# A change to a kernel

A Trainium2 kernel in raw Bass. Each change is traced through the code before it is run; then its result is given, and at the end why.

## The inputs

From the reference program:

~~~python
kernel_name = 'mk_adj_preln_d4_adj_r2_574c8e'
~~~

The reference program's inputs, by name, type and shape:

~~~text
x: float32 [4096, 128]
adj: float32 [4096, 4096]
L0_gnn_W: float32 [128, 128]
L0_gnn_a: float32 [64]
L1_gnn_W_self: float32 [128, 128]
L1_gnn_W_neigh: float32 [128, 128]
L2_gnn_W_msg: float32 [128, 128]
L2_gnn_b_msg: float32 [128]
L2_gnn_W_ih: float32 [384, 128]
L2_gnn_W_hh: float32 [384, 128]
L2_gnn_b_ih: float32 [384]
L2_gnn_b_hh: float32 [384]
L3_gnn_embed: float32 [128, 128]
L3_gnn_layer: float32 [256, 128]
L3_gnn_embed_bias: float32 [128]
L3_gnn_layer_bias: float32 [128]
~~~

## The kernel

This version passes the check below. Parts that the changes do not touch are left out, as marked.

~~~python
import concourse.bass as bass
from concourse import mybir
from contextlib import ExitStack
P = 128
N = 4096
D = 128
NT = N // P
TG = 4
NG = NT // TG
GW = TG * P
HEADS = 4
HD = D // HEADS
SPLIT = 1024.0
EPS_LN = 1e-5
EPS_BALL = 1e-7
MAX_TANH = 1.0 - 1e-6
SERIES_BELOW = 0.25
WIDE_SPREAD = 8.0
PIECE_T = NT // 2
PIECE = PIECE_T * P
NPIECE = 2 * NT
NBUF = 3
DVE_PART = PIECE // 2
ONE_FP8 = float(0x38)
PIECES_STATS, PIECES_PROJ, PIECES_SPLIT, PIECES_MAIN = 1, 1, 1, 5
HI = D + HEADS + 1
LO = D + HEADS
OPW = HI + LO
CHUNKS = N // GW
TURNS_START, TURNS_ROWS, TURNS_MASK, TURNS_LOGITS, TURNS_OUT, TURNS_OPERAND = 3, 11, 3, 3, 4, 7
TURNS_HEAD = 4 + TURNS_LOGITS * CHUNKS + 5 + TURNS_OUT * CHUNKS + 1
TURNS_TILE = TURNS_MASK * CHUNKS + HEADS * TURNS_HEAD
TURN_ROWS = TURNS_START
TURN_ATTEND = TURN_ROWS + TURNS_ROWS * NT
TURN_OPERAND = TURN_ATTEND + TURNS_TILE * NT
TURN_END = TURN_OPERAND + TURNS_OPERAND * NT
MASKED = 1e9
M_SELF, M_NEIGH, M_MSG, M_HR, M_HZ, M_HN, M_EMB, M_TOP, M_BOT = range(9)
NM = 9
M_IH = NM
N_RAW = (NM + 3) * D
R_EMB, R_LAY = 0, D
R_COL = 2 * D
N_ROWS = R_COL + 8
W_TOP = 4096.0
def build_graph_stack(nc, x_rows, adj_pieces, proj, consts0, matrices, vectors, p1_rows, out_rows):
    fp32, fp16, u8, u32 = mybir.dt.float32, mybir.dt.float16, mybir.dt.uint8, mybir.dt.uint32
    fp8 = mybir.dt.float8e4
    ALU = mybir.AluOpType
    ACT = mybir.ActivationFunctionType
    AX = mybir.AxisListType
    import math
    SCALE = 1.0 / math.sqrt(HD)
    with ExitStack() as ctx:
        def sb(name, shape, dt):
            return ctx.enter_context(nc.sbuf_tensor(name, shape, dt))
        def sem(name):
            return ctx.enter_context(nc.semaphore(name))
# ... lines 59 to 71 left out
        ssh = sb("ssh", [P, NT], fp32)
# ... lines 73 to 87 left out
        def take_words(n):
            at[0] += n
            return region_st[:, at[0] - n:at[0]]
# ... lines 91 to 95 left out
        def work():
            return take_words(GW)
        aT16, msgT, rT, zT, dT, row16, h3T16, z_rows = [work() for _ in range(8)]
# ... lines 99 to 101 left out
        aT16 = aT16.bitcast(fp16).rearrange("p (a n) -> p a n", a=2)
# ... lines 103 to 106 left out
        p1_in = region_st[:, work0 + 2 * GW:work0 + 4 * GW]
        junk = w[:].rearrange("p t h -> p (t h)")
        junk8 = junk.bitcast(u8)
        b3e, b3l = vec[:, R_EMB:R_EMB + D], vec[:, R_LAY:R_LAY + D]
        b_msg = vec[:, R_COL:R_COL + 1]
        b_ih, b_hh = vec[:, R_COL + 1:R_COL + 4], vec[:, R_COL + 4:R_COL + 7]
        def col4(i):
            return scr[:, 4 * i:4 * i + 4]
        def tiles(v):
            return v.rearrange("p (t d) -> p t d", d=D)
        def tile(v, t):
            return v[:, t * D:(t + 1) * D]
        (NRM, CL, LNP, LNM, PP, SER, MASK, AT, KAP) = range(0, 18, 2)
        (NE_Z, NE_H, SSH, SSE, DOT, NE_E, N2, TH, ALF, XY, X2, TT, NUM, DEN, CA, CB, SSZ, SSA, BETA, SSC,
         COEF) = range(18, 39)
        Z_ONLY, H_ONLY, BOTH = (0, 1), (1, 2), (0, 2)
        def pair(i, part):
            return scr[:, 4 * (i + part[0]):4 * (i + part[1])]
        dve_junk = small[:, 80:208].bitcast(u8)
        STEPS_2, STEPS_3 = 59, 49
        y2e, y2l, brz, b_hn = scr[:, 158:159], scr[:, 159:160], scr[:, 160:162], scr[:, 162:163]
        top, w_scale, w_unscale = scr[:, 163:172], scr[:, 172:181], scr[:, 181:190]
        w_unsplit = scr[:, 190:199]
        topall, ih_scale = scr[:, 199:208], scr[:, 208:210]
        mhalf, phalf = small[:, 4:8], small[:, 8:12]
        ext, extall = small[:, 211:220], small[:, 220:229]
        shift = small[:, 28:32]
        rden = small[:, 32:48]
        ones_col = small[:, 48:49]
        odd, wide = small[:, 208:209], small[:, 209:210]
        flag = small[0:1, 210:211].bitcast(mybir.dt.int32)
# ... lines 138 to 147 left out
        a16, gxn, wa_wide = hT[:, 0:GW // 2].bitcast(fp16), hT[:, GW // 2:GW // 2 + D], hT[:, GW // 2 + D:GW]
        acc = ctx.enter_context(nc.psum_tensor("acc", [P, 8, GW], fp32))
        agg = acc[:, 0:2, :]
        bank = [acc[:, i, :] for i in range(8)]
        tr16 = bank[2].bitcast(fp16).rearrange("p (a n) -> p a n", a=2)
        S = {n: sem(n) for n in (
            "x_in", "proj_in", "c0_in", "c1_in", "landed", "conv_v", "conv_s",
            "consts_set", "dve_step", "act_step", "pool_step",
            "ve_ready", "rs_ready", "st_free", "wa_full", "wa_done", "xn0_ready", "tr0_full", "hT0_ready", "xp_full", "xp_read",
            "ext_ready", "extall_ready", "shift_ready", "w_ready", "whi_ready", "wlo_ready", "y_ready", "hi0_ready", "op0_ready",
            "acc_full", "acc_read", "xnew_ready", "hi_ready", "hs_ready",
            "top_ready", "topall_ready", "w16_ready", "odd_ready", "odd_sum", "flag_ready", "turn", "gen_in",
            "pre_tr", "pre_hT", "agg_full", "aThi_ready", "aT_ready", "l1_self", "l1_neigh",
            "msg_full", "msg_ready", "gates_full", "rz_ready", "t_ready", "n_ready", "u_ready", "uT_full",
            "relu_ready", "row16hi_ready", "row16_ready", "ssh_ready", "x3_ready", "h3_tr", "h3T_ready", "emb_full", "top_full", "p1_ready", "p1_out", "p1_in",
            "nrmh_ready", "nrme_ready", "nrmz_ready", "sqe_ready", "sqz_ready", "ln_in", "ln_out", "th_in", "th_out",
            "z_ready", "coef_ready", "zs_ready", "bhi_ready", "norms_full", "ssa_ready", "ssc_ready", "p2_full", "v_ready",
            "x4_ready", "out_done")}
        landing = [sem(f"landing{b}") for b in range(NBUF)]
        block = ctx.enter_context(nc.Block())
        def tile_of(g, t):
            return bass.ds(g * TG + t, 1)
        def group_of(g):
            return bass.ds(g * TG, TG)
        class Steps:
            def __init__(self, eng, s):
                self.eng, self.s, self.base, self.g, self.per, self.k = eng, s, 0, 0, 0, 0
            def loop(self, g, per):
                self.g, self.per, self.k = g, per, 0
            def end(self, trips):
                assert self.k == self.per, (self.k, self.per)
                self.base += trips * self.per
                self.g, self.per, self.k = 0, 0, 0
            def step(self, ins):
                ins.then_inc(self.s, 1)
                self.k += 1
                if not self.per:
                    self.base, self.k = self.base + 1, 0
            def settle(self):
                self.eng.wait_ge(self.s, self.base + self.g * self.per + self.k)
            def link(self, ins):
                self.step(ins)
                self.settle()
        @block.sync
        def _(sp):
# ... lines 193 to 199 left out
            def relay_and_refill(r, n_of, b):
                nxt = (b + 1) % NBUF
                sp.wait_ge(landing[nxt], 16 * r + (32 if nxt == 0 else 16))
                sp.sem_inc(S["landed"], 1)
                sp.wait_ge(S["conv_v"], n_of + 1)
                sp.wait_ge(S["conv_s"], n_of + 1)
                sp.dma_start(stage[:, b, :], adj_pieces[bass.ds(n_of + NBUF, 1)].rearrange("a p n -> p (a n)")
                             if not isinstance(n_of, int) else adj_pieces[n_of + NBUF]).then_inc(landing[b], 16)
            rounds = (NPIECE - NBUF) // NBUF
            with sp.Fori(0, rounds) as r:
# ... lines 210 to 236 left out
            with sp.Fori(0, NG) as g:
                sp.wait_ge(S["p1_ready"], g + 1)
                sp.dma_start(p1_rows[:, group_of(g), :], tiles(p1_sb)).then_inc(S["p1_out"], 16)
            sp.wait_ge(S["p1_out"], 16 * NG + 16)
            sp.wait_ge(S["uT_full"], NG)
            def fetch_p1(g):
                buf = p1_in[:, bass.ds(g % 2 * GW, GW)] if not isinstance(g, int) else p1_in[:, g % 2 * GW:(g % 2 + 1) * GW]
                sp.dma_start(tiles(buf), p1_rows[:, group_of(g), :]).then_inc(S["p1_in"], 16)
            def store(g):
                sp.wait_ge(S["x4_ready"], g + 1)
                sp.dma_start(out_rows[:, group_of(g), :], x[:, group_of(g), :]).then_inc(S["out_done"], 16)
            fetch_p1(0)
            sp.wait_ge(S["p1_in"], 16)
            fetch_p1(1)
            with sp.Fori(0, NG - 2) as g:
                store(g)
                sp.wait_ge(S["p1_in"], g * 16 + 32)
                fetch_p1(g + 2)
            store(NG - 2)
# ... lines 256 to 258 left out
        def _(dve):
            v = nc.vector
            me = Steps(dve, S["dve_step"])
            def copy(dst, src):
                return v.tensor_scalar(dst, src, 1.0, None, ALU.mult)
            def convert(n):
                dve.wait_ge(S["landed"], n + 1)
                adj_flat = adj[:].rearrange("p i j n -> p (i j n)")
                src = region_st[:, bass.ds((n % NBUF) * PIECE, DVE_PART)]
                v.tensor_scalar(adj_flat[:, bass.ds(n * PIECE, DVE_PART)], src, ONE_FP8, None, ALU.mult).then_inc(S["conv_v"], 1)
            def anchor():
                v.memset(small[:, 50:51], 0.0)
            def statistics(g):
                anchor()
                for t in range(TG):
                    me.step(v.bn_stats(st[:, t, :], x[:, tile_of(g, t), :].rearrange("p a d -> p (a d)")))
                me.settle()
                anchor()
                for t in range(TG):
                    me.step(v.bn_aggr(mv[:, t, :], st[:, t, :]))
                me.settle()
                me.step(copy(mean[:, group_of(g)].rearrange("p (t a) -> p t a", a=1), mv[:, :, 0:1]))
                v.tensor_scalar(rs[:, group_of(g)].rearrange("p (t a) -> p t a", a=1), mv[:, :, 1:2], EPS_LN,
                                1.0 / SPLIT ** 2, ALU.add, ALU.mult).then_inc(S["ve_ready"], 1)
            def normalised(g, dst, steps=True):
                for t in range(TG):
                    last = v.tensor_scalar(dst(t), x[:, tile_of(g, t), :].rearrange("p a d -> p (a d)"),
                                           mean[:, tile_of(g, t)],
                                           rs[:, tile_of(g, t)], ALU.subtract, ALU.mult)
                    if steps and t < TG - 1:
                        me.step(last)
                return last
# ... lines 291 to 309 left out
            def early_rows(g):
                normalised(g, lambda t: xn_early[:, bass.ds(g % 2, 1), t, :].rearrange("p a d -> p (a d)")
                           if not isinstance(g, int) else xn_early[:, g % 2, t, :], steps=False).then_inc(S["xn0_ready"], 1)
# ... lines 313 to 368 left out
            def operand(g, count, xnew, hs):
                dve.wait_ge(S["rs_ready"], g + NG + count + 1)
                normalised(g, lambda t: xnew[:, t, :]).then_inc(S["xnew_ready"], 1)
                dve.wait_ge(S["hi_ready"], g + count + 1)
                dve.wait_ge(S["xnew_ready"], g + count + 1)
                v.scalar_tensor_tensor(hs[:, group_of(g), 1, :], xnew, 0.0, hs[:, group_of(g), 0, :],
                                       ALU.max, ALU.subtract).then_inc(S["hs_ready"], 1)
                dve.wait_ge(S["hs_ready"], g + count + 1)
# ... lines 377 to 383 left out
                def row_of(v3, i):
                    return v3[:, bass.ds(i, 1), :].rearrange("p a d -> p (a d)")
                def tile_statistics(i, at, scale):
                    dve.wait_ge(turn, at)
                    anchor()
                    v.bn_stats(gst, row_of(x, i)).then_inc(turn, 1)
                    dve.wait_ge(turn, at + 1)
                    anchor()
                    v.bn_aggr(gmv, gst).then_inc(turn, 1)
                    dve.wait_ge(turn, at + 2)
                    v.tensor_scalar(grs, gmv[:, 1:2], EPS_LN, scale, ALU.add, ALU.mult).then_inc(turn, 1)
                    dve.wait_ge(turn, at + 4)
                    v.tensor_scalar(gxn, row_of(x, i), gmv[:, 0:1], grs, ALU.subtract, ALU.mult).then_inc(turn, 1)
# ... lines 397 to 499 left out
            def low_aggregate(g, count):
                dve.wait_ge(S["aThi_ready"], g + count + 1)
                src = agg[:, bass.ds((g + count) % 2, 1), :].rearrange("p a n -> p (a n)")
                v.scalar_tensor_tensor(aT16[:, 1, :], src, 1.0 / SPLIT, aT16[:, 0, :], ALU.mult,
                                       ALU.subtract).then_inc(S["aT_ready"], 1)
# ... lines 505 to 518 left out
            C = col4
            def artanh_start(part):
                nrm, (clipped, floored) = pair(NE_Z, part), (pair(CL, part), pair(NRM, part))
                me.step(v.tensor_scalar(floored, nrm, EPS_BALL, None, ALU.max))
                v.tensor_scalar(clipped, nrm, EPS_BALL, MAX_TANH, ALU.max, ALU.min).then_inc(S["ln_in"], 1)
            def artanh_series(part, count):
                clipped, square, series = pair(CL, part), pair(PP, part), pair(SER, part)
                dve.wait_ge(S["ln_in"], count)
                me.link(v.tensor_tensor(square, clipped, clipped, ALU.mult))
                me.step(v.reciprocal(pair(KAP, part), pair(NRM, part)))
                me.link(v.tensor_scalar(series, square, 1.0 / 11, None, ALU.mult))
                for k in (9, 7, 5, 3):
                    me.link(v.scalar_tensor_tensor(series, series, 1.0 / k, square, ALU.add, ALU.mult))
                me.step(v.scalar_tensor_tensor(series, series, 1.0, clipped, ALU.add, ALU.mult))
                me.step(v.tensor_scalar(pair(MASK, part), clipped, SERIES_BELOW, None, ALU.is_lt))
            def artanh_finish(part, count):
                series, at = pair(SER, part), pair(AT, part)
                dve.wait_ge(S["ln_out"], count)
                me.link(v.tensor_tensor(at, pair(LNP, part), pair(LNM, part), ALU.subtract))
                me.link(v.scalar_tensor_tensor(series, at, -0.5, series, ALU.mult, ALU.add))
                me.link(v.tensor_tensor(series, series, pair(MASK, part), ALU.mult))
                me.link(v.scalar_tensor_tensor(at, at, 0.5, series, ALU.mult, ALU.add))
                me.link(v.tensor_tensor(pair(KAP, part), at, pair(KAP, part), ALU.mult))
            def dots(e_tiles, bias, scale):
                for t in range(TG):
                    me.step(v.tensor_tensor_reduce(out=tile(dve_junk, t), in0=e_tiles(t), in1=bias, scale=scale,
                                                   scalar=0.0, op0=ALU.mult, op1=ALU.add, accum_out=C(DOT)[:, t:t + 1]))
            def exp_argument(kappa):
                me.link(v.tensor_tensor(C(N2), C(NE_E), kappa, ALU.mult))
                v.tensor_scalar(C(N2), C(N2), EPS_BALL, None, ALU.max).then_inc(S["th_in"], 1)
            def sum_coefficients(kappa, th_count, y2):
                dve.wait_ge(S["th_in"], th_count)
                me.link(v.reciprocal(C(ALF), C(N2)))
                me.link(v.tensor_tensor(C(ALF), C(ALF), kappa, ALU.mult))
                dve.wait_ge(S["th_out"], th_count)
                me.link(v.tensor_tensor(C(ALF), C(ALF), C(TH), ALU.mult))
                me.step(v.tensor_tensor(C(XY), C(ALF), C(DOT), ALU.mult))
                me.link(v.tensor_tensor(C(X2), C(ALF), C(ALF), ALU.mult))
                me.step(v.tensor_scalar(C(TT), C(XY), 2.0, 1.0, ALU.mult, ALU.add))
                me.link(v.tensor_tensor(C(X2), C(X2), C(SSE), ALU.mult))
                me.step(v.scalar_tensor_tensor(C(NUM), C(TT), y2, C(ALF), ALU.add, ALU.mult))
                me.step(v.scalar_tensor_tensor(C(DEN), C(X2), y2, C(TT), ALU.mult, ALU.add))
                me.link(v.tensor_scalar(C(CB), C(X2), -1.0, 1.0, ALU.mult, ALU.add))
                me.link(v.tensor_scalar(C(DEN), C(DEN), EPS_BALL, None, ALU.max))
                me.link(v.reciprocal(C(DEN), C(DEN)))
                me.step(v.tensor_tensor(C(CA), C(NUM), C(DEN), ALU.mult))
                me.link(v.tensor_tensor(C(CB), C(CB), C(DEN), ALU.mult))
            def ball_rows(e_tiles, bias):
                for t in range(TG):
                    me.step(v.tensor_scalar(tile(z_rows, t), e_tiles(t), C(CA)[:, t:t + 1], None, ALU.mult))
                me.settle()
                for t in range(TG):
                    last = v.scalar_tensor_tensor(tile(z_rows, t), bias, C(CB)[:, t:t + 1], tile(z_rows, t), ALU.mult, ALU.add)
                    if t < TG - 1:
                        me.step(last)
                last.then_inc(S["z_ready"], 1)
            def layer2(a, b, c):
                A, B, E = a is not None, b is not None, c is not None
                if A:
                    low_aggregate(a, NG)
                if B:
                    dve.wait_ge(S["rs_ready"], b + 3 * NG + 1)
                    normalised(b, lambda t: tile(dT, t)).then_inc(S["xnew_ready"], 1)
                if E:
                    ball_rows(lambda t: tile(bank[3], t), b3e)
                if B:
                    dve.wait_ge(S["row16hi_ready"], b + 1)
                    v.scalar_tensor_tensor(row16[:, 1, :, :], tiles(dT), 0.0, row16[:, 0, :, :], ALU.max,
                                           ALU.subtract).then_inc(S["row16_ready"], 1)
                part = BOTH if B and E else H_ONLY if B else Z_ONLY
                count = b + 1 if B else NG + 1
                if E:
                    dve.wait_ge(S["nrmz_ready"], c + 1)
                if B:
                    dve.wait_ge(S["nrmh_ready"], b + 1)
                if B or E:
                    artanh_start(part)
                if B:
                    me.step(copy(ssh[:, group_of(b)], C(SSH)))
                if B or E:
                    artanh_series(part, count)
                if A:
                    me.step(v.tensor_tensor(dT, hT16[:, 0, :], hT16[:, 1, :], ALU.add))
                    dve.wait_ge(S["gates_full"], a + 1)
                    dve.wait_ge(S["rz_ready"], a + 1)
                    me.link(v.scalar_tensor_tensor(rT, bank[7], b_hn, rT, ALU.add, ALU.mult))
                    v.scalar_tensor_tensor(rT, rT, w_unsplit[:, M_HN:M_HN + 1], bank[6], ALU.mult,
                                           ALU.add).then_inc(S["t_ready"], 1)
                    dve.wait_ge(S["n_ready"], a + 1)
                    me.link(v.scalar_tensor_tensor(dT, dT, 1.0 / SPLIT, rT, ALU.mult, ALU.subtract))
                    me.link(v.tensor_tensor(zT, zT, dT, ALU.mult))
                    v.tensor_tensor(zT, zT, rT, ALU.add).then_inc(S["u_ready"], 1)
                if B or E:
                    artanh_finish(part, count)
                if E:
                    v.tensor_scalar(C(COEF), pair(KAP, Z_ONLY), SPLIT, None, ALU.mult).then_inc(S["coef_ready"], 1)
                if B:
                    dve.wait_ge(S["sqe_ready"], b + 1)
                    dots(lambda t: tile(bank[3], t), b3e, w_unsplit[:, M_EMB:M_EMB + 1])
                    dve.wait_ge(S["nrme_ready"], b + 1)
                    exp_argument(pair(KAP, H_ONLY))
                if A:
                    dve.wait_ge(S["uT_full"], a + 1)
                    v.tensor_tensor(x[:, group_of(a), :], x[:, group_of(a), :], tiles(bank[7]), ALU.add).then_inc(S["x3_ready"], 1)
                    dve.wait_ge(S["x3_ready"], a + 1)
                    statistics(a)
                if E:
                    dve.wait_ge(S["bhi_ready"], c + 1)
                    v.tensor_tensor(hs_a[:, group_of(c), 1, :], tiles(z_rows), hs_a[:, group_of(c), 0, :],
                                    ALU.subtract).then_inc(S["hs_ready"], 1)
                if B:
                    sum_coefficients(pair(KAP, H_ONLY), b + 1, y2e)
                    me.link(v.tensor_scalar(C(CA), C(CA), w_unsplit[:, M_EMB:M_EMB + 1], None, ALU.mult))
                if E:
                    dve.wait_ge(S["hs_ready"], c + 2 * NG + 1)
            layer2(0, None, None)
            layer2(1, 0, None)
            with dve.Fori(2, NG) as g:
                me.loop(g - 2, STEPS_2)
                layer2(g, g - 1, g - 2)
            me.end(NG - 2)
            layer2(None, NG - 1, NG - 2)
            layer2(None, None, NG - 1)
            with dve.Fori(0, NG) as g:
                me.loop(g, STEPS_3)
                low_aggregate(g, 2 * NG)
                dve.wait_ge(S["norms_full"], g + 1)
                copy(C(SSA), bank[5][:, 0:TG]).then_inc(S["ssa_ready"], 1)
                dve.wait_ge(S["nrmh_ready"], g + NG + 1)
                v.tensor_scalar(C(N2), C(NE_H), EPS_BALL, None, ALU.max).then_inc(S["th_in"], 1)
                dve.wait_ge(S["th_in"], g * 2 + NG + 1)
                me.link(v.reciprocal(C(BETA), C(N2)))
                dve.wait_ge(S["th_out"], g * 2 + NG + 1)
                me.link(v.tensor_tensor(C(BETA), C(BETA), C(TH), ALU.mult))
                me.step(v.tensor_scalar(C(COEF), C(BETA), w_unscale[:, M_BOT:M_BOT + 1], None, ALU.mult))
                me.link(v.tensor_tensor(C(SSC), C(BETA), C(BETA), ALU.mult))
                me.link(v.tensor_tensor(C(SSC), C(SSC), C(SSA), ALU.mult))
                v.tensor_tensor(C(SSC), C(SSC), ssh[:, group_of(g)], ALU.add).then_inc(S["ssc_ready"], 1)
                dve.wait_ge(S["p1_in"], g * 16 + 16)
                dve.wait_ge(S["p2_full"], g + 1)
                def vrow(t):
                    return tile(dT, t)
                for t in range(TG):
                    last = v.scalar_tensor_tensor(vrow(t), tile(bank[3], t), C(COEF)[:, t:t + 1],
                                                  p1_in[:, bass.ds(g % 2 * GW + t * D, D)], ALU.mult, ALU.add)
                    if t < TG - 1:
                        me.step(last)
                last.then_inc(S["v_ready"], 1)
                dve.wait_ge(S["nrmz_ready"], g + NG + 1)
                artanh_start(Z_ONLY)
                artanh_series(Z_ONLY, g + NG + 2)
                artanh_finish(Z_ONLY, g + NG + 2)
                dve.wait_ge(S["v_ready"], g + 1)
                dots(vrow, b3l, 1.0)
                dve.wait_ge(S["nrme_ready"], g + NG + 1)
                exp_argument(pair(KAP, Z_ONLY))
                sum_coefficients(pair(KAP, Z_ONLY), g * 2 + NG + 2, y2l)
                ball_rows(vrow, b3l)
                dve.wait_ge(S["z_ready"], g + NG + 1)
                v.tensor_tensor(x[:, group_of(g), :], x[:, group_of(g), :], tiles(z_rows), ALU.add).then_inc(S["x4_ready"], 1)
                dve.wait_ge(S["x4_ready"], g + 1)
            me.end(NG)
        @block.gpsimd
        def _(pool):
            q = nc.gpsimd
            def power(dst, src, half):
                return q.tensor_tensor(dst, src, half, ALU.pow)
            pool.wait_ge(S["consts_set"], 1)
            def inverse_deviation(g, count):
                pool.wait_ge(S["ve_ready"], g + count + 1)
                power(rs[:, group_of(g)], rs[:, group_of(g)], mhalf).then_inc(S["rs_ready"], 1)
            with pool.Fori(0, NG) as g:
                inverse_deviation(g, 0)
            pool.wait_ge(S["ext_ready"], 1)
            q.partition_all_reduce(extall, ext, P, bass.bass_isa.ReduceOp.max).then_inc(S["extall_ready"], 1)
            with pool.Fori(0, NG) as g:
                inverse_deviation(g, NG)
            pool.wait_ge(S["flag_ready"], 1)
            general = pool.value_load(flag, min_val=0, max_val=1)
            with pool.If(general > 0):
                for first, per in ((TURN_ROWS, TURNS_ROWS), (TURN_OPERAND, TURNS_OPERAND)):
                    with pool.Fori(0, NT) as i:
                        pool.wait_ge(S["turn"], i * per + (first + 3))
                        power(grs, grs, mhalf[:, 0:1]).then_inc(S["turn"], 1)
                pool.wait_ge(S["turn"], TURN_END + 1)
            pool.wait_ge(S["top_ready"], 1)
            q.partition_all_reduce(topall, top, P, bass.bass_isa.ReduceOp.max).then_inc(S["topall_ready"], 1)
            with pool.Fori(0, NG) as g:
                inverse_deviation(g, 2 * NG)
            def norm_h(g):
                pool.wait_ge(S["ssh_ready"], g + 1)
                power(col4(NE_H), col4(SSH), phalf).then_inc(S["nrmh_ready"], 1)
            def norm_e(g, count):
                pool.wait_ge(S["sqe_ready"], g + count + 1)
                power(col4(NE_E), col4(SSE), phalf).then_inc(S["nrme_ready"], 1)
            def norm_z(g):
                pool.wait_ge(S["sqz_ready"], g + 1)
                power(col4(NE_Z), col4(SSZ), phalf).then_inc(S["nrmz_ready"], 1)
            inverse_deviation(0, 3 * NG)
            with pool.Fori(1, NG) as g:
                norm_h(g - 1)
                norm_e(g - 1, 0)
                inverse_deviation(g, 3 * NG)
                norm_z(g - 1)
            norm_h(NG - 1)
            norm_e(NG - 1, 0)
            norm_z(NG - 1)
            with pool.Fori(0, NG) as g:
                pool.wait_ge(S["ssa_ready"], g + 1)
                power(col4(NE_H), col4(SSA), phalf).then_inc(S["nrmh_ready"], 1)
                pool.wait_ge(S["ssc_ready"], g + 1)
                power(col4(NE_Z), col4(SSC), phalf).then_inc(S["nrmz_ready"], 1)
                norm_e(g, NG)
        @block.scalar
        def _(act):
            a = nc.scalar
            def convert(n):
                act.wait_ge(S["landed"], n + 1)
                adj_flat = adj[:].rearrange("p i j n -> p (i j n)")
                a.activation(adj_flat[:, bass.ds(n * PIECE + DVE_PART, PIECE - DVE_PART)],
                             region_st[:, bass.ds((n % NBUF) * PIECE + DVE_PART, PIECE - DVE_PART)], ACT.Copy,
                             scale=ONE_FP8).then_inc(S["conv_s"], 1)
            def relu_rows_T(g):
                act.wait_ge(S["tr0_full"], g + 1)
                dst = hT_early[:, bass.ds(g % 2, 1), :].rearrange("p a n -> p (a n)") if not isinstance(g, int) else hT_early[:, g % 2, :]
                a.activation(dst, bank[4], ACT.Relu, scale=1.0 / SPLIT).then_inc(S["hT0_ready"], 1)
            def projections(g):
                act.wait_ge(S["xp_full"], g + 1)
                for half in range(2):
                    b = bank[5 + half][:, 0:2 * (D + HEADS)].rearrange("p (t c) -> p t c", c=D + HEADS)
                    a.activation(xp[:, bass.ds(g * TG + 2 * half, 2), :], b[:, :, 0:D], ACT.Copy)
                    last = a.activation(w[:, bass.ds(g * TG + 2 * half, 2), :], b[:, :, D:D + HEADS], ACT.Copy)
                last.then_inc(S["xp_read"], 1)
# ... lines 752 to 761 left out
            for h in range(HEADS):
                wh = w[:, :, h:h + 1].rearrange("p t a -> p (t a)")
                a.activation(wh, wh, ACT.Exp, bias=shift[:, h:h + 1], scale=SCALE).then_inc(S["w_ready"], 1)
            act.wait_ge(S["w_ready"], HEADS)
            a.copy(op0[:, :, D:D + HEADS], w[:]).then_inc(S["whi_ready"], 1)
            n0 = NG * (PIECES_STATS + PIECES_PROJ)
            with act.Fori(0, NG) as g:
                act.wait_ge(S["y_ready"], g + 1)
                a.copy(op0[:, group_of(g), 0:D], xp[:, group_of(g), :]).then_inc(S["hi0_ready"], 1)
                convert(g + n0)
            def high_part(g, cnt, src, hs, func):
                act.wait_ge(S["xnew_ready"], g + cnt + 1)
                a.activation(hs[:, group_of(g), 0, :], src, func).then_inc(S["hi_ready"], 1)
            n1 = n0 + NG * PIECES_SPLIT
            with act.Fori(0, NG) as g:
                for i in range(PIECES_MAIN):
                    convert(g * PIECES_MAIN + (n1 + i))
                high_part(g, 0, xn, hs_a, ACT.Relu)
            def own_rows_T(g, cnt):
                act.wait_ge(S["pre_tr"], g + cnt + 1)
                a.activation(hT16, tr16, ACT.Copy).then_inc(S["pre_hT"], 1)
            def high_aggregate(g, cnt, square):
                act.wait_ge(S["agg_full"], g + cnt + 1)
                src = agg[:, bass.ds((g + cnt) % 2, 1), :].rearrange("p a n -> p (a n)")
                if square:
                    a.activation(msgT, src, ACT.Square, scale=1.0 / SPLIT)
                a.activation(aT16[:, 0, :], src, ACT.Copy, scale=1.0 / SPLIT).then_inc(S["aThi_ready"], 1)
            def square_sums(src, sums, scale=1.0):
                for t in range(TG):
                    last = a.activation(tile(junk8, t), src(t), ACT.Square, scale=scale, accum_out=sums[:, t:t + 1])
                return last
            def logarithms(part, n):
                act.wait_ge(S["ln_in"], n)
                a.activation(pair(LNP, part), pair(CL, part), ACT.Ln, bias=1.0)
                a.activation(pair(LNM, part), pair(CL, part), ACT.Ln, bias=1.0, scale=-1.0).then_inc(S["ln_out"], 1)
            def tanh_of(n):
                act.wait_ge(S["th_in"], n)
                a.activation(col4(TH), col4(N2), ACT.Tanh).then_inc(S["th_out"], 1)
            act.wait_ge(S["flag_ready"], 1)
            general = act.value_load(flag, min_val=0, max_val=1)
            with act.If(general > 0):
                with act.Fori(0, NT) as i:
# ... lines 804 to 812 left out
            def layer2(s, b, c):
                A, B, E = s is not None, b is not None, c is not None
                if A:
                    if not (isinstance(s, int) and s == 0):
                        act.wait_ge(S["u_ready"], s)
                    own_rows_T(s, NG)
                    high_aggregate(s, NG, False)
                if B:
                    act.wait_ge(S["xnew_ready"], b + 2 * NG + 1)
                    a.activation(row16[:, 0, :, :], tiles(dT), ACT.Relu).then_inc(S["row16hi_ready"], 1)
                if A:
                    act.wait_ge(S["msg_full"], s + 1)
                    a.activation(msgT, bank[6], ACT.Relu, bias=b_msg, scale=w_unscale[:, M_MSG:M_MSG + 1]).then_inc(S["msg_ready"], 1)
                if E:
                    act.wait_ge(S["z_ready"], c + 1)
                    square_sums(lambda t: tile(z_rows, t), col4(SSZ)).then_inc(S["sqz_ready"], 1)
                if B:
                    act.wait_ge(S["row16_ready"], b + 1)
                    a.activation(dT, dT, ACT.Relu).then_inc(S["relu_ready"], 1)
                    act.wait_ge(S["relu_ready"], b + 1)
                    square_sums(lambda t: tile(dT, t), col4(SSH), 1.0 / SPLIT).then_inc(S["ssh_ready"], 1)
                if A:
                    act.wait_ge(S["gates_full"], s + 1)
                    a.activation(rT, bank[4], ACT.Sigmoid, bias=brz[:, 0:1], scale=w_unsplit[:, M_HR:M_HR + 1])
                    a.activation(zT, bank[5], ACT.Sigmoid, bias=brz[:, 1:2], scale=w_unsplit[:, M_HZ:M_HZ + 1]).then_inc(S["rz_ready"], 1)
                if B:
                    act.wait_ge(S["h3_tr"], b + 1)
                    a.activation(h3T16, tr16, ACT.Copy).then_inc(S["h3T_ready"], 1)
                if A:
                    act.wait_ge(S["t_ready"], s + 1)
                    a.activation(rT, rT, ACT.Tanh, bias=b_ih[:, 2:3]).then_inc(S["n_ready"], 1)
                if B or E:
                    logarithms(BOTH if B and E else H_ONLY if B else Z_ONLY, b + 1 if B else NG + 1)
                if B:
                    act.wait_ge(S["emb_full"], b + 1)
                    square_sums(lambda t: tile(bank[3], t), col4(SSE), w_unsplit[:, M_EMB:M_EMB + 1]).then_inc(S["sqe_ready"], 1)
                    act.wait_ge(S["top_full"], b + 1)
                    act.wait_ge(S["p1_out"], b * 16 + 16)
                    a.activation(p1_sb, bank[4], ACT.Copy, scale=w_unsplit[:, M_TOP:M_TOP + 1]).then_inc(S["p1_ready"], 1)
                    tanh_of(b + 1)
                if E:
                    act.wait_ge(S["coef_ready"], c + 1)
                    act.wait_ge(S["sqz_ready"], c + 1)
                    for t in range(TG):
                        r = tile(z_rows, t)
                        last = a.activation(r, r, ACT.Copy, scale=col4(COEF)[:, t:t + 1])
                    last.then_inc(S["zs_ready"], 1)
                    act.wait_ge(S["zs_ready"], c + 1)
                    a.activation(hs_a[:, group_of(c), 0, :], tiles(z_rows), ACT.Copy).then_inc(S["bhi_ready"], 1)
            act.wait_ge(S["w16_ready"], 1)
            layer2(0, None, None)
            layer2(1, 0, None)
            with act.Fori(2, NG) as g:
                layer2(g, g - 1, g - 2)
            layer2(None, NG - 1, NG - 2)
            layer2(None, None, NG - 1)
            with act.Fori(0, NG) as g:
                high_aggregate(g, 2 * NG, True)
                tanh_of(g * 2 + NG + 1)
                act.wait_ge(S["v_ready"], g + 1)
                square_sums(lambda t: tile(dT, t), col4(SSE)).then_inc(S["sqe_ready"], 1)
                logarithms(Z_ONLY, g + NG + 2)
                tanh_of(g * 2 + NG + 2)
        @block.tensor
        def _(pe):
            mm = nc.tensor.matmul
            adj8 = adj[:].bitcast(fp8)
            def transposes(src, dst):
                for t in range(TG):
                    last = nc.tensor.transpose(dst[:, t * D:(t + 1) * D], src(t), ident[:])
                return last
            def per_tile(srcT, weights, dst):
                for t in range(TG):
                    last = mm(dst[:, t * D:(t + 1) * D], srcT[:, t * D:(t + 1) * D], weights, start=True, stop=True)
                return last
            pe.wait_ge(S["proj_in"], 16)
            mm(bank[4][:, 0:HEADS], pw[:, D:2 * D], pw[:, 2 * D:2 * D + HEADS], start=True, stop=True).then_inc(S["wa_full"], 1)
            pe.wait_ge(S["wa_done"], 1)
            pe.wait_ge(S["c0_in"], 16)
            for g in range(NG):
                pe.wait_ge(S["xn0_ready"], g + 1)
                transposes(lambda t: xn_early[:, g % 2, t, :], bank[4]).then_inc(S["tr0_full"], 1)
                pe.wait_ge(S["hT0_ready"], g + 1)
                if g:
# ... lines 897 to 903 left out
            for it in range(NT):
# ... lines 905 to 914 left out
                last.then_inc(S["acc_full"], 1)
            def split_transposes(src):
                for part in range(2):
                    for t in range(TG):
                        last = nc.tensor.transpose(tr16[:, part, t * D:(t + 1) * D], src(part, t), ident16[:])
                return last
            def rows_times(srcT, m, dst):
                for t in range(TG):
                    for part, other in ((0, 0), (0, 1), (1, 0)):
                        last = mm(tile(dst, t), srcT[:, part, t * D:(t + 1) * D], w16[:, other, m, :],
                                  start=(part + other == 0), stop=(part == 1))
                return last
            def matrix_times(m, srcT, dst, stop=True):
                for other, part in ((0, 0), (0, 1), (1, 0)):
                    last = mm(dst, w16[:, other, m, :], srcT[:, part, :], start=(part + other == 0), stop=(stop and other == 1))
                return last
            def own_transposes(s):
                c = s % NG
                if s == 0:
                    pe.wait_ge(S["w16_ready"], 1)
                hs = hs_a if s < NG else hs_b
                split_transposes(lambda part, t: hs[:, c * TG + t, part, :]).then_inc(S["pre_tr"], 1)
            def own_self(s):
                pe.wait_ge(S["pre_hT"], s + 1)
                if s:
                    pe.wait_ge(S["xnew_ready"], s + NG)
                else:
                    pe.wait_ge(S["w16_ready"], 1)
                rows_times(hT16, M_SELF, bank[4]).then_inc(S["l1_self"], 1)
            def neighbours(s):
                pe.wait_ge(S["aT_ready"], s + 1)
                rows_times(aT16, M_NEIGH, bank[3]).then_inc(S["l1_neigh"], 1)
            def hidden_gates(s):
                pe.wait_ge(S["pre_hT"], s + 1)
# ... lines 949 to 958 left out
            def message(s):
                pe.wait_ge(S["aT_ready"], s + 1)
                if s > NG:
                    pe.wait_ge(S["t_ready"], s - NG)
                matrix_times(M_MSG, aT16, bank[6]).then_inc(S["msg_full"], 1)
            def message_gates(s):
                pe.wait_ge(S["msg_ready"], s - NG + 1)
                mm(bank[4], tile(w_ih, 0), msgT, start=False, stop=True)
                mm(bank[5], tile(w_ih, 1), msgT, start=False, stop=True)
                mm(bank[6], tile(w_ih, 2), msgT, start=True, stop=True).then_inc(S["gates_full"], 1)
            def update_back(s):
                pe.wait_ge(S["u_ready"], s - NG + 1)
                for t in range(TG):
                    last = nc.tensor.transpose(tile(bank[7], t), tile(zT, t), ident[:])
                last.then_inc(S["uT_full"], 1)
            def new_transposes(s):
                pe.wait_ge(S["row16_ready"], s - NG + 1)
                split_transposes(lambda part, t: row16[:, part, t, :]).then_inc(S["h3_tr"], 1)
            def embed(s):
                pe.wait_ge(S["h3T_ready"], s - NG + 1)
                if s > NG:
                    pe.wait_ge(S["z_ready"], s - NG)
                rows_times(h3T16, M_EMB, bank[3]).then_inc(S["emb_full"], 1)
            def own_part(s):
                if s > NG:
                    pe.wait_ge(S["p1_ready"], s - NG)
                if s + 1 < 2 * NG:
                    pe.wait_ge(S["rz_ready"], s - NG + 2)
                rows_times(h3T16, M_TOP, bank[4]).then_inc(S["top_full"], 1)
            def norms(s):
                pe.wait_ge(S["aT_ready"], s + 1)
                for t in range(TG):
                    last = mm(bank[5][:, t:t + 1], tile(msgT, t), ones_col, start=True, stop=True)
                last.then_inc(S["norms_full"], 1)
            def bottom(s):
                if s == 2 * NG:
                    pe.wait_ge(S["z_ready"], NG)
                rows_times(aT16, M_BOT, bank[3]).then_inc(S["p2_full"], 1)
            own = {1: {44: own_transposes, 56: own_self}, 2: {62: own_transposes}, 3: {}}
            after = {1: {8: neighbours},
                     2: {1: hidden_gates, 6: message, 11: message_gates},
                     3: {6: norms, 9: bottom}}
            late = {15: new_transposes, 26: embed, 32: own_part}
            back = {44: update_back}
            final = {36: update_back, 45: new_transposes, 46: embed, 47: own_part}
            pe.wait_ge(S["acc_read"], NG)
            pe.wait_ge(S["odd_ready"], 1)
            mm(bank[0][0:1, 0:1], odd, ones_col, start=True, stop=True).then_inc(S["odd_sum"], 1)
            pe.wait_ge(S["flag_ready"], 1)
            general = pe.value_load(flag, min_val=0, max_val=1)
            with pe.If(general > 0):
                turn = S["turn"]
                pe.wait_ge(turn, 1)
                mm(bank[0][:, 0:2 * HEADS], gw[:, D:2 * D], gw[:, 2 * D:2 * D + 2 * HEADS], start=True, stop=True).then_inc(turn, 1)
                with pe.Fori(0, NT) as i:
                    at = i * TURNS_ROWS + TURN_ROWS
                    pe.wait_ge(turn, at + 6)
                    nc.tensor.transpose(bank[0][:, 0:D], gxn, ident[:]).then_inc(turn, 1)
                    pe.wait_ge(turn, at + 9)
                    mm(bank[1][:, 0:D], tile(pT, 0), gw[:, 0:D], start=True, stop=True).then_inc(turn, 1)
                with pe.Fori(0, NT) as i:
                    at = i * TURNS_TILE + TURN_ATTEND
# ... lines 1021 to 1025 left out
                    for h in range(HEADS):
                        k = CHUNKS * TURNS_MASK + h * TURNS_HEAD
                        pe.wait_ge(turn, at + (k + 2))
                        mm(bank[1][:, 0:1], tile(pT, 0), wa[:, HEADS + h:HEADS + h + 1],
                           start=True, stop=True).then_inc(turn, 1)
                        for c in range(CHUNKS):
                            pe.wait_ge(turn, at + (k + 4 + c * TURNS_LOGITS))
                            mm(bank[2], wa_wide, hT_all[:, c * GW:(c + 1) * GW], start=True, stop=True).then_inc(turn, 1)
                        k += 4 + CHUNKS * TURNS_LOGITS + 5
                        for c in range(CHUNKS):
                            pe.wait_ge(turn, at + (k + c * TURNS_OUT))
                            transposes(lambda t: logits[:, (c * TG + t) * P:(c * TG + t + 1) * P], bank[3]).then_inc(turn, 1)
                            pe.wait_ge(turn, at + (k + c * TURNS_OUT + 2))
                            for t in range(TG):
# ... lines 1040 to 1043 left out
            for s in range(3 * NG):
                layer, c = s // NG + 1, s % NG
                hs = hs_b if layer == 2 else hs_a
                if s >= 2:
                    pe.wait_ge(S["aT_ready"], s - 1)
                dst = agg[:, s % 2, :].rearrange("p (a b) -> p a b", a=TG)
                for k in range(2 * NT):
# ... lines 1051 to 1068 left out
def kernel(**inputs):
# ... lines 1070 to 1094 left out
    args = [nc.dram_tensor(k, a.shape, _mybir.dt.from_np(a.dtype), kind="ExternalInput").ap() for k, a in arrays.items()]
    p1 = nc.dram_tensor("p1_rows", (P, NT, D), _mybir.dt.float32, kind="Internal").ap()
    out = nc.dram_tensor("out_rows", (P, NT, D), _mybir.dt.float32, kind="ExternalOutput").ap()
# ... lines 1098 to 1101 left out
~~~

## The check

Each version is built for the chip and then run in the instruction-level simulator with its race detector on. The run must end, and the outputs must be finite and agree with the reference within bounds. A version can fail by a data race, a semaphore race, a deadlock, NaN or inf, wrong values, a read of memory that it has not written, or a refusal by the build. The simulator fills memory that was never written with NaN and refuses most reads of bytes that still belong to an earlier tile.

## Change 1, to the kernel above

~~~diff
--- before.py
+++ after.py
@@ -119,6 +119,7 @@
         (NRM, CL, LNP, LNM, PP, SER, MASK, AT, KAP) = range(0, 18, 2)
         (NE_Z, NE_H, SSH, SSE, DOT, NE_E, N2, TH, ALF, XY, X2, TT, NUM, DEN, CA, CB, SSZ, SSA, BETA, SSC,
          COEF) = range(18, 39)
+        N2A, THA = 53, 54
         Z_ONLY, H_ONLY, BOTH = (0, 1), (1, 2), (0, 2)
         def pair(i, part):
             return scr[:, 4 * (i + part[0]):4 * (i + part[1])]
@@ -160,7 +161,7 @@
             "pre_tr", "pre_hT", "agg_full", "aThi_ready", "aT_ready", "l1_self", "l1_neigh",
             "msg_full", "msg_ready", "gates_full", "rz_ready", "t_ready", "n_ready", "u_ready", "uT_full",
             "relu_ready", "row16hi_ready", "row16_ready", "ssh_ready", "x3_ready", "h3_tr", "h3T_ready", "emb_full", "top_full", "p1_ready", "p1_out", "p1_in",
-            "nrmh_ready", "nrme_ready", "nrmz_ready", "sqe_ready", "sqz_ready", "ln_in", "ln_out", "th_in", "th_out",
+            "nrmh_ready", "nrme_ready", "nrmz_ready", "sqe_ready", "sqz_ready", "ln_in", "ln_out", "th_in", "th_out", "tha_in", "tha_out", "asq_ready",
             "z_ready", "coef_ready", "zs_ready", "bhi_ready", "norms_full", "ssa_ready", "ssc_ready", "p2_full", "v_ready",
             "x4_ready", "out_done")}
         landing = [sem(f"landing{b}") for b in range(NBUF)]
@@ -639,45 +640,61 @@
             me.end(NG - 2)
             layer2(None, NG - 1, NG - 2)
             layer2(None, None, NG - 1)
-            with dve.Fori(0, NG) as g:
-                me.loop(g, STEPS_3)
-                low_aggregate(g, 2 * NG)
-                dve.wait_ge(S["norms_full"], g + 1)
-                copy(C(SSA), bank[5][:, 0:TG]).then_inc(S["ssa_ready"], 1)
-                dve.wait_ge(S["nrmh_ready"], g + NG + 1)
-                v.tensor_scalar(C(N2), C(NE_H), EPS_BALL, None, ALU.max).then_inc(S["th_in"], 1)
-                dve.wait_ge(S["th_in"], g * 2 + NG + 1)
-                me.link(v.reciprocal(C(BETA), C(N2)))
-                dve.wait_ge(S["th_out"], g * 2 + NG + 1)
-                me.link(v.tensor_tensor(C(BETA), C(BETA), C(TH), ALU.mult))
-                me.step(v.tensor_scalar(C(COEF), C(BETA), w_unscale[:, M_BOT:M_BOT + 1], None, ALU.mult))
-                me.link(v.tensor_tensor(C(SSC), C(BETA), C(BETA), ALU.mult))
-                me.link(v.tensor_tensor(C(SSC), C(SSC), C(SSA), ALU.mult))
-                v.tensor_tensor(C(SSC), C(SSC), ssh[:, group_of(g)], ALU.add).then_inc(S["ssc_ready"], 1)
-                dve.wait_ge(S["p1_in"], g * 16 + 16)
-                dve.wait_ge(S["p2_full"], g + 1)
+            def layer3(a, b):
+                A, B = a is not None, b is not None
                 def vrow(t):
                     return tile(dT, t)
-                for t in range(TG):
-                    last = v.scalar_tensor_tensor(vrow(t), tile(bank[3], t), C(COEF)[:, t:t + 1],
-                                                  p1_in[:, bass.ds(g % 2 * GW + t * D, D)], ALU.mult, ALU.add)
-                    if t < TG - 1:
-                        me.step(last)
-                last.then_inc(S["v_ready"], 1)
-                dve.wait_ge(S["nrmz_ready"], g + NG + 1)
-                artanh_start(Z_ONLY)
-                artanh_series(Z_ONLY, g + NG + 2)
-                artanh_finish(Z_ONLY, g + NG + 2)
-                dve.wait_ge(S["v_ready"], g + 1)
-                dots(vrow, b3l, 1.0)
-                dve.wait_ge(S["nrme_ready"], g + NG + 1)
-                exp_argument(pair(KAP, Z_ONLY))
-                sum_coefficients(pair(KAP, Z_ONLY), g * 2 + NG + 2, y2l)
-                ball_rows(vrow, b3l)
-                dve.wait_ge(S["z_ready"], g + NG + 1)
-                v.tensor_tensor(x[:, group_of(g), :], x[:, group_of(g), :], tiles(z_rows), ALU.add).then_inc(S["x4_ready"], 1)
-                dve.wait_ge(S["x4_ready"], g + 1)
-            me.end(NG)
+                if A:
+                    low_aggregate(a, 2 * NG)
+                if B:
+                    dve.wait_ge(S["nrmz_ready"], b + NG + 1)
+                    artanh_start(Z_ONLY)
+                    artanh_series(Z_ONLY, b + NG + 2)
+                if A:
+                    dve.wait_ge(S["norms_full"], a + 1)
+                    copy(C(SSA), bank[5][:, 0:TG]).then_inc(S["ssa_ready"], 1)
+                if B:
+                    dots(vrow, b3l, 1.0)
+                    artanh_finish(Z_ONLY, b + NG + 2)
+                    dve.wait_ge(S["nrme_ready"], b + NG + 1)
+                    exp_argument(pair(KAP, Z_ONLY))
+                if A:
+                    dve.wait_ge(S["nrmh_ready"], a + NG + 1)
+                    v.tensor_scalar(C(N2A), C(NE_H), EPS_BALL, None, ALU.max).then_inc(S["tha_in"], 1)
+                if B:
+                    sum_coefficients(pair(KAP, Z_ONLY), b + NG + 1, y2l)
+                if A:
+                    dve.wait_ge(S["tha_in"], a + 1)
+                    me.link(v.reciprocal(C(BETA), C(N2A)))
+                    dve.wait_ge(S["tha_out"], a + 1)
+                    me.link(v.tensor_tensor(C(BETA), C(BETA), C(THA), ALU.mult))
+                    me.step(v.tensor_scalar(C(COEF), C(BETA), w_unscale[:, M_BOT:M_BOT + 1], None, ALU.mult))
+                    me.link(v.tensor_tensor(C(SSC), C(BETA), C(BETA), ALU.mult))
+                    me.link(v.tensor_tensor(C(SSC), C(SSC), C(SSA), ALU.mult))
+                    v.tensor_tensor(C(SSC), C(SSC), ssh[:, group_of(a)], ALU.add).then_inc(S["ssc_ready"], 1)
+                if B:
+                    ball_rows(vrow, b3l)
+                    dve.wait_ge(S["z_ready"], b + NG + 1)
+                    v.tensor_tensor(x[:, group_of(b), :], x[:, group_of(b), :], tiles(z_rows), ALU.add).then_inc(S["x4_ready"], 1)
+                if A:
+                    dve.wait_ge(S["p1_in"], a * 16 + 16)
+                    dve.wait_ge(S["p2_full"], a + 1)
+                    for t in range(TG):
+                        p1_t = p1_in[:, bass.ds(a % 2 * GW + t * D, D)] if not isinstance(a, int) else \
+                            p1_in[:, a % 2 * GW + t * D:a % 2 * GW + (t + 1) * D]
+                        last = v.scalar_tensor_tensor(vrow(t), tile(bank[3], t), C(COEF)[:, t:t + 1], p1_t, ALU.mult, ALU.add)
+                        if t < TG - 1:
+                            me.step(last)
+                    last.then_inc(S["v_ready"], 1)
+                    dve.wait_ge(S["v_ready"], a + 1)
+                if B:
+                    dve.wait_ge(S["x4_ready"], b + 1)
+            layer3(0, None)
+            with dve.Fori(1, NG) as g:
+                me.loop(g - 1, STEPS_3)
+                layer3(g, g - 1)
+            me.end(NG - 1)
+            layer3(None, NG - 1)
         @block.gpsimd
         def _(pool):
             q = nc.gpsimd
@@ -723,12 +740,16 @@
             norm_h(NG - 1)
             norm_e(NG - 1, 0)
             norm_z(NG - 1)
-            with pool.Fori(0, NG) as g:
+            def norms_3(g):
                 pool.wait_ge(S["ssa_ready"], g + 1)
                 power(col4(NE_H), col4(SSA), phalf).then_inc(S["nrmh_ready"], 1)
                 pool.wait_ge(S["ssc_ready"], g + 1)
                 power(col4(NE_Z), col4(SSC), phalf).then_inc(S["nrmz_ready"], 1)
-                norm_e(g, NG)
+            norms_3(0)
+            with pool.Fori(1, NG) as g:
+                norm_e(g - 1, NG)
+                norms_3(g)
+            norm_e(NG - 1, NG)
         @block.scalar
         def _(act):
             a = nc.scalar
@@ -783,9 +804,9 @@
             def high_aggregate(g, cnt, square):
                 act.wait_ge(S["agg_full"], g + cnt + 1)
                 src = agg[:, bass.ds((g + cnt) % 2, 1), :].rearrange("p a n -> p (a n)")
+                a.activation(aT16[:, 0, :], src, ACT.Copy, scale=1.0 / SPLIT).then_inc(S["aThi_ready"], 1)
                 if square:
-                    a.activation(msgT, src, ACT.Square, scale=1.0 / SPLIT)
-                a.activation(aT16[:, 0, :], src, ACT.Copy, scale=1.0 / SPLIT).then_inc(S["aThi_ready"], 1)
+                    a.activation(msgT, src, ACT.Square, scale=1.0 / SPLIT).then_inc(S["asq_ready"], 1)
             def square_sums(src, sums, scale=1.0):
                 for t in range(TG):
                     last = a.activation(tile(junk8, t), src(t), ACT.Square, scale=scale, accum_out=sums[:, t:t + 1])
@@ -866,13 +887,22 @@
                 layer2(g, g - 1, g - 2)
             layer2(None, NG - 1, NG - 2)
             layer2(None, None, NG - 1)
-            with act.Fori(0, NG) as g:
-                high_aggregate(g, 2 * NG, True)
-                tanh_of(g * 2 + NG + 1)
-                act.wait_ge(S["v_ready"], g + 1)
-                square_sums(lambda t: tile(dT, t), col4(SSE)).then_inc(S["sqe_ready"], 1)
-                logarithms(Z_ONLY, g + NG + 2)
-                tanh_of(g * 2 + NG + 2)
+            def layer3(c, b):
+                A, B = c is not None, b is not None
+                if A:
+                    high_aggregate(c, 2 * NG, True)
+                if B:
+                    act.wait_ge(S["v_ready"], b + 1)
+                    square_sums(lambda t: tile(dT, t), col4(SSE)).then_inc(S["sqe_ready"], 1)
+                    logarithms(Z_ONLY, b + NG + 2)
+                    tanh_of(b + NG + 1)
+                if A:
+                    act.wait_ge(S["tha_in"], c + 1)
+                    a.activation(col4(THA), col4(N2A), ACT.Tanh).then_inc(S["tha_out"], 1)
+            layer3(0, None)
+            with act.Fori(1, NG) as g:
+                layer3(g, g - 1)
+            layer3(None, NG - 1)
         @block.tensor
         def _(pe):
             mm = nc.tensor.matmul
@@ -986,18 +1016,19 @@
                     pe.wait_ge(S["rz_ready"], s - NG + 2)
                 rows_times(h3T16, M_TOP, bank[4]).then_inc(S["top_full"], 1)
             def norms(s):
-                pe.wait_ge(S["aT_ready"], s + 1)
+                pe.wait_ge(S["asq_ready"], s - 2 * NG + 1)
                 for t in range(TG):
                     last = mm(bank[5][:, t:t + 1], tile(msgT, t), ones_col, start=True, stop=True)
                 last.then_inc(S["norms_full"], 1)
             def bottom(s):
+                pe.wait_ge(S["aT_ready"], s + 1)
                 if s == 2 * NG:
                     pe.wait_ge(S["z_ready"], NG)
                 rows_times(aT16, M_BOT, bank[3]).then_inc(S["p2_full"], 1)
             own = {1: {44: own_transposes, 56: own_self}, 2: {62: own_transposes}, 3: {}}
             after = {1: {8: neighbours},
                      2: {1: hidden_gates, 6: message, 11: message_gates},
-                     3: {6: norms, 9: bottom}}
+                     3: {5: norms, 9: bottom}}
             late = {15: new_transposes, 26: embed, 32: own_part}
             back = {44: update_back}
             final = {36: update_back, 45: new_transposes, 46: embed, 47: own_part}
~~~

### Trace

1. The diff, hunk by hunk.
- Hunk 1: new names `N2A, THA = 53, 54`, columns of `scr` through `col4`.
- Hunk 2: semaphores `tha_in`, `tha_out`, `asq_ready`.
- Hunk 3: the DVE layer-3 loop becomes `layer3(a, b)`, with prologue, `Fori(1, NG)` and epilogue; it touches `dT`, `z_rows`, bank[3], bank[5], `p1_in`, `x` and the small columns.
- Hunk 4: Pool `norms_3(0)`, then `norm_e(g-1)`, `norms_3(g)`, then `norm_e(7)`.
- Hunk 5: in `high_aggregate` the Copy into `aT16` now precedes the Square into `msgT`; the Square increments `asq_ready`. Both read `agg` (banks 0 and 1).
- Hunk 6: ScalarE `layer3(c, b)`.
- Hunk 7: `norms` waits on `asq_ready`, `bottom` on `aT_ready`; `norms` moves to k=5.

2. New columns. `col4(53)` is `scr[:, 212:216]`, `col4(54)` is `216:220`. The highest printed use is `ih_scale = scr[:, 208:210]`. The allocation of `scr` lies in the lines left out, so the bound cannot be checked. DVE writes N2A before `tha_in`, ScalarE writes THA after `tha_in` and before `tha_out`; both first reads follow writes.

3. Step count. NG = 8. Part A: BETA link, link, step, link, link = 5, vrow steps 3, total 8. Part B: artanh_start 1, artanh_series 9, dots 4, artanh_finish 5, exp_argument 1, sum_coefficients 13, ball_rows 4+3 = 7, total 40. That gives 48 against `STEPS_3 = 49`. Recount of sum_coefficients: ALF three links (3), XY, X2, TT, X2 (7), NUM, DEN, CB (10), DEN max, reciprocal (12), CA, CB (14). So B = 41 and the total is 49; the assert in `end` holds. Prologue and epilogue run with `per` 0 and advance `base` directly.

4. Counters. `th_in` stands at 8 after layer 2; layer 3 now adds one per b, so `b + NG + 1` is 9 for b=0 and 16 for b=7, the same on DVE and in `tanh_of`. `ln_in` stands at 9, b=0 makes 10 = `b + NG + 2`. `asq_ready` for s=16 needs 1, for s=23 needs 8. `nrmh_ready`, `nrmz_ready`, `nrme_ready` each gain one per group from 8, from Pool only.

5. Can trip g=1 (a=1, b=0) deadlock? DVE: `aThi_ready` 18 from ScalarE's first instruction; `nrmz_ready` 9 from `norms_3(0)`, fed by the prologue. ScalarE waits `v_ready` 1 (prologue), increments `sqe_ready` 9, Pool `norm_e(0)` follows. `ln_in` 10 is raised before DVE waits for `norms_full` 2, which needs only `asq_ready` 2. Then `ssa_ready` 2, `nrmh_ready` 10, `th_in` 9, `tha_in` 2; ScalarE takes `tanh_of(9)` then the THA tanh, in DVE's order. `ssc_ready` 2 is raised before the next trip waits for `nrmz_ready` 10. No cycle appears. The loop placing PE's hooks is left out.

6. Is the Square still kept apart from DVE's read of the same bank? ScalarE now issues:
`a.activation(aT16[:, 0, :], src, ACT.Copy, ...).then_inc(S["aThi_ready"], 1)`
`a.activation(msgT, src, ACT.Square, ...).then_inc(S["asq_ready"], 1)`
DVE's `low_aggregate` has one wait, `dve.wait_ge(S["aThi_ready"], g + count + 1)`, then reads `src = agg[:, (g + count) % 2, :]`. For g=0, count=16 both engines read bank 0, all 128 partitions, 512 columns; for g=1 bank 1; for g=7 bank 1. Before the change the Square came ahead of the Copy that signals, so ScalarE had no later access to that bank. Now the completion of the Copy releases DVE at the moment when the Square, next in ScalarE's queue, runs. DVE never waits on `asq_ready`; the Square never waits on `aT_ready`. The Trainium skill, page "PSUM — Partial Sum Buffer", states that any two engines on one bank and quadrant at once raise a collision error, a ScalarE read with a VectorE read included, and that the readers mostly get wrong data. This pair is unordered on every trip, first at group 0 of layer 3.

7. Does PE's rewrite of the aggregate bank follow the Square? The accumulation for s=18 into bank 0 starts after `pe.wait_ge(S["aT_ready"], s - 1)`, value 17, which covers DVE's read and the Copy for s=16 but no longer the Square. It is covered instead if `norms(16)`, with its wait `asq_ready` 1, is issued during accumulation 17, before 18 begins. The dispatch of `after` is left out, so this stays open.

8. bank[5]. `norms(s+1)` overwrites columns 0:4 that DVE copies for group c. `asq_ready` c+2 comes from ScalarE's Square in trip c+1, which follows its wait `tha_in` c+1 in trip c; that follows `nrmh_ready`, which follows `ssa_ready` c+1, attached to the copy. Closed by that chain.

9. bank[3]. `bottom(s+1)` waits `aT_ready` s+2, raised by `low_aggregate(a+1)`, issued after `dve.wait_ge(S["v_ready"], a + 1)`; the vrow reads of bank[3] are done. `aT16` high half is rewritten by the Copy of c+1 after `agg_full` of s+1; that `bottom(s)` precedes the end of that accumulation rests on the unseen dispatch. `msgT` is rewritten after `tha_in` c+1, which follows `norms_full` c+1.

10. `dT`. The vrow writes of a come after `ball_rows(b)` settles and after `z_ready`; ScalarE's `square_sums` of b finished before `nrme_ready` b+9. `dots` of b follows the `v_ready` wait of the previous trip. Ordered.

11. Small columns. Pool rewrites NE_Z after `ssc_ready` a+1; its reads in artanh_start(b) completed by the `ln_in` wait and later settles. NE_H is rewritten after `ssa_ready` a+2, later than the `tha_in` a+1 wait. SSE is rewritten after `v_ready` b+2, later than sum_coefficients(b). SSA is rewritten after the `nrmh_ready` wait of the previous trip. SSC of a+1 follows `nrmz_ready`. N2 is rewritten after `th_out` of the previous b. COEF is stepped, then settled by the SSC link before the vrow reads it.

12. `p1_in`. `fetch_p1(g + 2)` waits `x4_ready` g+1, raised in trip g+1, after the `v_ready` g+1 wait that ends the reads of buffer g%2. DVE in trip a waits `p1_in` 16a+16; for a=2 that is 48, whose fetch needs `x4_ready` 1 from trip 1 and the `p1_in` 32 wait. One fetch is in flight at a time, so the counts are unambiguous.

13. Weighing. Counts, steps and SBUF buffers close. The bound of `scr` and the PE dispatch are unseen and cannot carry the verdict. What the printed lines show is step 6: ScalarE's Square and DVE's low-part instruction read the same `agg` bank with nothing between them, on every layer-3 group. The doubt is that both are reads, which a detector may treat more mildly than the chip does. The forecast is a PSUM bank conflict on bank 0 at group 0 of layer 3, reported as a data race.

Verdict before the run: it fails with a data race (chance of passing: 36 in 100).

### Result

The version failed with a data race.

~~~text
PsumBankConflict: PSUM bank conflict (core 0): DVE READ(acc) and the earlier Activation READ(acc) both use PSUM bank 0, partitions 0-31, and nothing orders them: the earlier instruction is Activation instruction #393 and engine DVE is only synchronized with Activation instructions through #392.
Prior Instruction I-3465 : ACT Activation out=[dt.float32@region_st_set+2552:[[6144, 128], [1, 512]]] in=[dt.float32@acc_set:[[4096, 128], [1, 512]], 0, 0.0009765625, 0] func=ActivationFunctionType.Square  update:S[asq_ready]++1
Current Instruction I-2445 : DVE TensorScalarPtr wait:S[aThi_ready]>=17 out=[dt.float16@region_st_set+4592:[[12288, 128], [1, 512]]] in=[dt.float32@acc_set:[[4096, 128], [1, 512]], 0.0009765625, dt.float16@region_st_set+4080:[[12288, 128], [1, 512]]] op0=AluOpType.mult reverse0=False op1=AluOpType.subtract reverse1=False apply_transpose=False is_tensor_scalar_addr=False is_scalar_tensor_tensor=True is_tensor_tensor_scan=False negate_second_output=False  update:S[aT_ready]++1
~~~

## Trying a fix

Step 6 found this fault: Activation #393 is the `Square` that updates `asq_ready`, while DVE's `aThi_ready>=17` orders it only through #392, the `Copy`, on bank 0. A layer-3 wait on `asq_ready` before `low_aggregate` supplies the missing order and keeps the new instruction order.

~~~diff
--- before.py
+++ after.py
@@ -646,4 +646,5 @@
                     return tile(dT, t)
                 if A:
+                    dve.wait_ge(S["asq_ready"], a + 1)
                     low_aggregate(a, 2 * NG)
                 if B:
~~~

Group a raises `asq_ready` to a + 1, so DVE reads the aggregate bank only after both ScalarE reads. `aT_ready` then also orders PE's rewrite of that bank after the Square, which closes step 7. The Square needs nothing from DVE's current trip beyond what the Copy needs, so no cycle arises, and step counts stay unchanged. The remaining risk is a second fault in the overlapped loop or the left-out PE dispatch. Chance of passing: 88 in 100.

The patched version passed the check.

The patched version passed; it was not run on a chip. The run confirms that the conflict of step 6 is gone and that no second fault shows in the check. The wait cures the fault and keeps the rest of the change. It gives up the overlap of DVE's `low_aggregate` with the Square, so moving the Copy ahead no longer releases DVE before the Square. Issuing the Square ahead of the Copy in `high_aggregate` would be another place to mend.

## Why change 1 failed

The deciding rule stands in the message and in the Trainium skill, page "PSUM — Partial Sum Buffer": two engines on one bank and quadrant must be ordered, read against read included. Before the change the Square came ahead of the Copy that increments `aThi_ready`, on a queue that the page calls strict FIFO, so the one wait of `low_aggregate` covered both reads.

A chip would likely be harmed too (not run): the page reports a collision error with status 1004 and wrong data for colliding readers.

The trace in hindsight. Step 6 decided it. The result settles step 13's doubt: the detector reports read against read. Steps 2, 5, 7 and 9 rested on left-out lines. The patched version keeps `N2A, THA = 53, 54`, the layer-3 restructuring and `norms` at 5, so the `scr` bound and the dispatch hold in the simulator. Step 7's exposure of the Square to the rewrite of `agg` is absent there, since `aT_ready` again follows the Square, now through DVE's wait on `asq_ready`; whether it also bit the failing version is not shown by any run.

To carry over. When two instructions of one engine that access a PSUM bank are reordered, check that the increment releasing another engine onto that bank still sits on the last of them, or that the other engine also waits for the last one; reads by two different engines on one bank and quadrant need ordering as well.
